# A change to a kernel

A Trainium2 kernel in raw Bass. Each change is traced through the code before it is run; then its result is given, and at the end why.

## The inputs

From the reference program:

~~~python
kernel_name = 'mk_dlrm_tower_d1_rec_r8_8a80e6'
~~~

The reference program's inputs, by name, type and shape:

~~~text
r_bottom_output: float32 [2048, 128]
ids: int32 [2048, 26]
tbl_0: float32 [12500, 128]
tbl_1: float32 [125000, 128]
tbl_2: float32 [1250, 128]
tbl_3: float32 [12500, 128]
tbl_4: float32 [1250, 128]
tbl_5: float32 [12500, 128]
tbl_6: float32 [12500, 128]
tbl_7: float32 [1250, 128]
tbl_8: float32 [1250, 128]
tbl_9: float32 [1000, 128]
tbl_10: float32 [12500, 128]
tbl_11: float32 [12500, 128]
tbl_12: float32 [1250, 128]
tbl_13: float32 [1250, 128]
tbl_14: float32 [12500, 128]
tbl_15: float32 [1250, 128]
tbl_16: float32 [12500, 128]
tbl_17: float32 [1250, 128]
tbl_18: float32 [1250, 128]
tbl_19: float32 [1250, 128]
tbl_20: float32 [1250, 128]
tbl_21: float32 [1000, 128]
tbl_22: float32 [1000, 128]
tbl_23: float32 [1250, 128]
tbl_24: float32 [1000, 128]
tbl_25: float32 [1250, 128]
W_top1: float32 [479, 512]
b_top1: float32 [512]
W_top2: float32 [512, 256]
b_top2: float32 [256]
W_top3: float32 [256, 1]
~~~

## The kernel

This version passes the check below.

~~~python
import concourse.bass as bass
from concourse import mybir
from contextlib import ExitStack
import numpy as np
P = 128
BATCH = 2048
TABLES = 26
NF = TABLES + 1
TABLE_ROWS = [12500, 125000, 1250, 12500, 1250, 12500, 12500, 1250, 1250, 1000, 12500, 12500, 1250, 1250,
              12500, 1250, 12500, 1250, 1250, 1250, 1250, 1000, 1000, 1250, 1000, 1250]
HOT = [9, 21, 22, 24, 2]
COLD = [t for t in range(TABLES) if t not in HOT]
HP = 125
CUT = [TABLE_ROWS[t] // HP for t in HOT]
PARTS = 2
NHOT, NCOLD = len(HOT), len(COLD)
NR = NCOLD + 1
ORDER = [0] + [t + 1 for t in COLD] + [t + 1 for t in HOT]
ROWS = 4
SBLK = ROWS * P
HALF = SBLK // 2
NSB = BATCH // SBLK
Q = 4
GPR = P // Q
GU = 4
UNITS = GPR // GU
NJ = NF - 1
H1, H2 = 512, 256
CHUNKS = [(1, 16), (16, 22), (22, 27)]
PAIRS = [sum(range(a, b)) for a, b in CHUNKS]
NPAIR = sum(PAIRS)
JGROUPS = [list(range(j, min(j + 4, NF))) for j in range(1, NF, 4)]
FGROUPS = [list(range(f, min(f + 4, NR))) for f in range(0, NR, 4)]
def pair_rows():
    row = {}
    for i in range(NF):
        for j in range(i + 1, NF):
            row[(i, j)] = len(row)
    return [row[tuple(sorted((ORDER[i], ORDER[j])))] for j in range(1, NF) for i in range(j)]
def dlrm_tower(nc, bottom, ids, hot_ids, tables, w1, b1, w2, b2, w3, out):
    F32 = mybir.dt.float32
    F32R = mybir.dt.float32r
    I32 = mybir.dt.int32
    U32 = mybir.dt.uint32
    ALU = mybir.AluOpType
    ACT = mybir.ActivationFunctionType
    with ExitStack() as ctx:
        def sb(name, shape, dt=F32):
            return ctx.enter_context(nc.sbuf_tensor(name, shape, dt))
        def psum(name, shape):
            return ctx.enter_context(nc.psum_tensor(name, shape, F32))
        def sem(name):
            return ctx.enter_context(nc.semaphore(name))
        idx_all = sb("idx_all", [P, NSB, ROWS, NCOLD], U32)
        idx_cur = sb("idx_cur", [P, ROWS, NCOLD], U32)
        rows = sb("rows", [P, ROWS, NR, P])
        hot_hi = [sb(f"hot_hi_{n}", [HP, CUT[n], P], F32R) for n in range(NHOT)]
        hot_lo = [sb(f"hot_lo_{n}", [HP, CUT[n], P], F32R) for n in range(NHOT)]
        hot_idf = sb("hot_idf", [P, NSB, HALF], F32R)
        onehot = sb("onehot", [HP, 2, PARTS, max(CUT) // PARTS, HALF], F32R)
        rowid = {c: sb(f"rowid_{c}", [HP, c]) for c in sorted(set(CUT))}
        embT = sb("embT", [P, 2, P, 32])
        botT = sb("botT", [P, SBLK])
        gram = sb("gram", [P, ROWS * GPR, NJ])
        wide = sb("wide", [P, H1 // P * SBLK])
        zT = sb("zT", [P, len(CHUNKS), SBLK])
        zrow = wide[:, 0:NPAIR * Q].rearrange("p (n q) -> p n q", q=Q)
        h1T = wide[:].rearrange("p (o b) -> p o b", o=H1 // P)
        h2T = zT[:, 0:H2 // P, :]
        yrow = sb("yrow", [1, SBLK])
        w1_sb = sb("w1_sb", [P, len(CHUNKS) + 1, H1])
        w2_sb = sb("w2_sb", [P, H1 // P, H2])
        w3_sb = sb("w3_sb", [P, H2 // P])
        b1_sb = sb("b1_sb", [P, H1 // P])
        b2_sb = sb("b2_sb", [P, H2 // P])
        ident = sb("ident", [P, P])
        identR = sb("identR", [P, P], F32R)
        perm = sb("perm", [P, 32, Q])
        gram_flat = gram[:].rearrange("p g j -> p (g j)")
        narrow, broad = 8 * P, 10 * P
        staging = [gram_flat[0:HP, 0:narrow], gram_flat[0:HP, narrow:2 * narrow], gram_flat[0:HP, 2 * narrow:3 * narrow],
                   wide[0:HP, 0:narrow],
                   gram_flat[0:HP, 0:broad], gram_flat[0:HP, broad:2 * broad], wide[0:HP, 0:broad]][:NHOT]
        stage_after = [0, 0, 0, 0, 2, 3, 4]
        hot_int = zT[:].rearrange("p c b -> p (c b)").bitcast(I32)[0:2 * NHOT, 0:NSB * HALF]
        featP = psum("featP", [P, 2, 4, P])
        gramP = psum("gramP", [P, 2, 512])
        idsP = psum("idsP", [P, 2, 2, HALF])
        postP = psum("postP", [P, 2, 512])
        ids_in = sem("ids_in")
        hot_ids_in = sem("hot_ids_in")
        table_in = [sem(f"table_in_{n}") for n in range(NHOT)]
        weights_in = sem("weights_in")
        hi_ready = sem("hi_ready")
        lo_ready = sem("lo_ready")
        ident_zero = sem("ident_zero")
        ident_ready = sem("ident_ready")
        rowid_ready = sem("rowid_ready")
        idf_zero = sem("idf_zero")
        consts_ready = sem("consts_ready")
        idx_ready = sem("idx_ready")
        gathers_begun = sem("gathers_begun")
        rows_in = [[sem(f"rows_in_{r}_{g}") for g in range(len(FGROUPS))] for r in range(ROWS)]
        bottom_in = [sem(f"bottom_in_{r}") for r in range(ROWS)]
        rows_used = [sem(f"rows_used_{r}") for r in range(ROWS)]
        onehot_ready = sem("onehot_ready")
        onehot_used = sem("onehot_used")
        ids_full = [sem(f"ids_full_{b}") for b in range(2)]
        feat_full = [sem(f"feat_full_{b}") for b in range(2)]
        feat_free = [sem(f"feat_free_{b}") for b in range(2)]
        gram_full = [sem(f"gram_full_{b}") for b in range(2)]
        gram_free = [sem(f"gram_free_{b}") for b in range(2)]
        post_full = [sem(f"post_full_{b}") for b in range(2)]
        post_free = [sem(f"post_free_{b}") for b in range(2)]
        y_stored = sem("y_stored")
        y_free = sem("y_free")
        bottom_t = bottom.rearrange("(t p) d -> t p d", p=P)
        NWEIGHTS = 8
        def order(h, more):
            first, second = 2 * h, 2 * h + 1
            mine, next_ones = [[("rows", r, g) for g in range(len(FGROUPS))] for r in (first, second)]
            uses = [("hot", h, 0)]
            for n in range(1, NHOT):
                uses += [("hot", h, n)] + mine[:1]
                mine = mine[1:]
            uses += mine
            if more:
                uses.append(next_ones.pop(0))
            for u in range(UNITS):
                uses.append(("gram", first, u))
                if more and u >= 2 and next_ones:
                    uses.append(next_ones.pop(0))
            uses += next_ones
            return uses + [("gram", second, u) for u in range(UNITS)]
        FEAT = [x for h in range(2) for x in order(h, True) if x[0] != "gram"]
        HOT_OF = [[("hot", h, n) for n in range(NHOT)] for h in range(2)]
        GRAM = [("gram", r, u) for r in range(ROWS) for u in range(UNITS)]
        IDS = [(h, v) for h in range(2) for v in range((NHOT + 1) // 2)]
        POST = ([("pairs", c) for c in range(len(JGROUPS))] + [("pairsT", c) for c in range(3)]
                + [("hidden1", o) for o in range(H1 // P)] + [("hidden2", o) for o in range(H2 // P)] + [("y", 0)])
        def used(ring, s, item):
            u = ring.index(item)
            return u % 2, s * len(ring[u % 2::2]) + u // 2
        SB_BATCHES = 2 * NHOT * PARTS
        def batch_at(h, n, k):
            return (h * NHOT + n) * PARTS + k
        def onehot_place(h, n):
            return (h * NHOT + n) % 2
        block = ctx.enter_context(nc.Block())
        @block.sync
        def _(sp):
            sp.dma_start(idx_all[:], ids.rearrange("(s r p) f -> p s r f", p=P, r=ROWS)).then_inc(ids_in, 16)
            sp.dma_start(hot_int, hot_ids).then_inc(hot_ids_in, 16)
            for r in range(ROWS):
                sp.dma_start(rows[:, r, 0, :], bottom_t[r]).then_inc(bottom_in[r], 16)
            for n, t in enumerate(HOT):
                if stage_after[n]:
                    sp.wait_ge(lo_ready, stage_after[n])
                sp.dma_start(staging[n], tables[t].rearrange("(p c) d -> p (c d)", p=HP)).then_inc(table_in[n], 16)
            n = 0
            for c, k in enumerate(PAIRS):
                sp.dma_start(w1_sb[0:k, c, :], w1[n:n + k, :]).then_inc(weights_in, 16)
                n += k
            sp.dma_start(w1_sb[:, 3, :], w1[NPAIR:NPAIR + P, :]).then_inc(weights_in, 16)
            sp.dma_start(w2_sb[:], w2.rearrange("(c p) n -> p c n", p=P)).then_inc(weights_in, 16)
            for dst, src in ((w3_sb, w3), (b1_sb, b1), (b2_sb, b2)):
                sp.dma_start(dst[:], src).then_inc(weights_in, 16)
            def store(s):
                b, n = used(POST, s, ("y", 0))
                sp.wait_ge(post_free[b], n + 2)
                where = out[:, bass.ds(s * SBLK, SBLK)]
                sp.dma_start(where, yrow[0:1, :]).then_inc(y_stored, 16)
                sp.wait_ge(y_stored, (s + 1) * 16)
                sp.sem_inc(y_free, 1)
            sp.sem_inc(y_free, 1)
            with sp.Fori(0, NSB - 1) as s:
                for r in range(ROWS):
                    sp.wait_ge(rows_used[r], s + 2)
                    sp.dma_start(rows[:, r, 0, :],
                                 bottom_t[bass.ds((s + 1) * ROWS + r, 1), :, :].rearrange("t p d -> (t p) d")
                                 ).then_inc(bottom_in[r], 16)
                store(s)
            store(NSB - 1)
            sp.wait_ge(y_stored, 16 * NSB)
        @block.gpsimd
        def _(pool):
            nc.gpsimd.memset(ident[:], 0.0).then_inc(ident_zero, 1)
            pool.wait_ge(ident_zero, 1)
            nc.gpsimd.affine_select(out=ident[:], in_=ident[:], compare_op=ALU.not_equal, fill=1.0, base=0,
                                    pattern=[[-1, P]], channel_multiplier=1).then_inc(ident_ready, 1)
            for c in rowid:
                nc.gpsimd.iota(rowid[c][:], [[1, c]], base=0, channel_multiplier=c,
                               allow_small_or_imprecise_dtypes=True).then_inc(rowid_ready, 1)
            pool.wait_ge(ids_in, 16)
            with pool.Fori(0, NSB) as s:
                for r in range(ROWS):
                    pool.wait_ge(rows_used[r], s + 1)
                    nc.gpsimd.tensor_copy(idx_cur[:, r, :],
                                          idx_all[:, bass.ds(s, 1), r, :].rearrange("p s f -> p (s f)")
                                          ).then_inc(idx_ready, 1)
                    pool.wait_ge(idx_ready, s * ROWS + (r + 1))
                    pool.sem_inc(gathers_begun, 1)
                    for k, t in enumerate(COLD):
                        nc.gpsimd.indirect_dma_start(
                            rows[:, r, k + 1, :], None, tables[t],
                            bass.IndirectOffsetOnAxis(ap=idx_cur[:, r, k:k + 1], axis=0),
                        ).then_inc(rows_in[r][(k + 1) // 4], 16)
        def copy(eng, dst, src):
            return nc.vector.tensor_copy(dst, src) if eng is nc.vector else nc.scalar.copy(dst, src)
        def copy_hot(wait, eng, s, h, n):
            b, k = used(FEAT, s, ("hot", h, n))
            wait(feat_full[b], k + 1)
            for tile in range(2):
                last = copy(eng, embT[:, tile, :, NR + n], featP[:, b, tile, :])
            last.then_inc(feat_free[b], 1)
        def copy_rows(wait, eng, s, r, g):
            b, k = used(FEAT, s, ("rows", r, g))
            wait(feat_full[b], k + 1)
            feats = FGROUPS[g]
            if g == 0:
                copy(eng, botT[:, r * P:(r + 1) * P], featP[:, b, 0, :])
            copy(eng, embT[:, r % 2, :, feats[0]:feats[-1] + 1],
                 featP[:, b, 0:len(feats), :].rearrange("p f b -> p b f")).then_inc(feat_free[b], 1)
        def copy_gram(wait, eng, s, r, u):
            b, k = used(GRAM, s, ("gram", r, u))
            wait(gram_full[b], k + 1)
            lo = r * GPR + GU * u
            for q in range(Q):
                last = copy(eng, gram[32 * q:32 * q + 32, lo:lo + GU, :],
                            gramP[32 * q:32 * q + 32, b, 0:GU * Q * NJ].rearrange(
                                "p (g c) -> p g c", g=GU)[:, :, q * NJ:(q + 1) * NJ])
            last.then_inc(gram_free[b], 1)
        def copy_post(wait, eng, s, kind, c):
            b, k = used(POST, s, (kind, c))
            wait(post_full[b], k + 1)
            if kind == "pairs":
                for m, j in enumerate(JGROUPS[c]):
                    at = j * (j - 1) // 2
                    op = copy(eng, zrow[:, at:at + j, :].rearrange("p n q -> p (n q)"),
                              postP[:, b, m * P:m * P + Q * j])
            elif kind == "pairsT":
                n = PAIRS[c]
                op = copy(eng, zT[0:n, c, :].rearrange("p (g q) -> p g q", q=Q),
                          postP[0:n, b, :].rearrange("p (q g) -> p g q", q=Q))
            elif kind == "y":
                wait(y_free, s + 1)
                op = copy(eng, yrow[0:1, :], postP[0:1, b, :])
            else:
                dst = (h1T if kind == "hidden1" else h2T)[:, c, :]
                wait(weights_in, 16 * NWEIGHTS)
                bias = (b1_sb if kind == "hidden1" else b2_sb)[:, c:c + 1]
                if eng is nc.vector:
                    op = nc.vector.tensor_scalar(dst, postP[:, b, :], bias, 0.0, ALU.add, ALU.max)
                else:
                    op = nc.scalar.activation(dst, postP[:, b, :], ACT.Relu, bias=bias)
            op.then_inc(post_free[b], 1)
        def on_vector(item):
            return POST.index(item) % 2 == 0
        @block.vector
        def _(dve):
            wait = dve.wait_ge
            nc.vector.memset(embT[:, :, :, NF:32], 0.0).then_inc(consts_ready, 1)
            nc.vector.memset(hot_idf[:].bitcast(F32), 0.0).then_inc(idf_zero, 1)
            wait(ident_ready, 1)
            nc.vector.tensor_copy(perm[:], ident[:].rearrange("p (q i) -> p i q", q=Q)).then_inc(consts_ready, 1)
            nc.vector.tensor_copy(identR[:], ident[:]).then_inc(consts_ready, 1)
            wait(hot_ids_in, 16)
            wait(idf_zero, 1)
            nc.vector.tensor_copy(hot_idf[0:2 * NHOT, :, :].rearrange("p s b -> p (s b)"),
                                  hot_int).then_inc(consts_ready, 1)
            wait(rowid_ready, len(rowid))
            def split(n):
                wait(hi_ready, n + 1)
                nc.vector.tensor_tensor(hot_lo[n][:].rearrange("p c d -> p (c d)"), staging[n],
                                        hot_hi[n][:].bitcast(F32).rearrange("p c d -> p (c d)"),
                                        ALU.subtract).then_inc(lo_ready, 1)
            def make_onehot(s, h, n):
                b, k = used(IDS, s, (h, n // 2))
                if n % 2 == 0:
                    wait(ids_full[b], k + 1)
                m = CUT[n] // PARTS
                for k in range(PARTS):
                    wait(onehot_used, s * SB_BATCHES + (SB_BATCHES + batch_at(h, n, k) - 2 * PARTS + 1))
                    nc.vector.tensor_tensor(
                        onehot[:, onehot_place(h, n), k, 0:m, :],
                        idsP[0:HP, b, n % 2, :].unsqueeze(1).to_broadcast([HP, m, HALF]),
                        rowid[CUT[n]][:, k * m:(k + 1) * m].unsqueeze(2).to_broadcast([HP, m, HALF]),
                        ALU.is_equal).then_inc(onehot_ready, 1)
            def superblock(s, more):
                for h in range(2):
                    for n in range(2, NHOT):
                        make_onehot(s, h, n)
                    if h == 0 or more:
                        for n in range(2):
                            make_onehot(*((s, 1) if h == 0 else (s + 1, 0)), n)
                for item in POST:
                    if on_vector(item):
                        copy_post(wait, nc.vector, s, *item)
            for free in (feat_free, gram_free, post_free):
                for b in range(2):
                    dve.sem_inc(free[b], 1)
            dve.sem_inc(onehot_used, SB_BATCHES)
            for n in range(NHOT):
                split(n)
                if n < 2:
                    make_onehot(0, 0, n)
            with dve.Fori(0, NSB - 1) as s:
                superblock(s, True)
            superblock(NSB - 1, False)
        @block.scalar
        def _(act):
            wait = act.wait_ge
            for n in range(NHOT):
                wait(table_in[n], 16)
                nc.scalar.copy(hot_hi[n][:].rearrange("p c d -> p (c d)"), staging[n]).then_inc(hi_ready, 1)
            def superblock(s, more):
                for h in range(2):
                    for kind, x, y in order(h, h == 0 or more):
                        copy_of = {"hot": copy_hot, "rows": copy_rows, "gram": copy_gram}[kind]
                        copy_of(wait, nc.scalar, s, x, y)
                for item in POST:
                    if not on_vector(item):
                        copy_post(wait, nc.scalar, s, *item)
            with act.Fori(0, NSB - 1) as s:
                superblock(s, True)
            superblock(NSB - 1, False)
        @block.tensor
        def _(pe):
            wait = pe.wait_ge
            for r in range(ROWS):
                pe.sem_inc(rows_used[r], 1)
            wait(ident_ready, 1)
            wait(consts_ready, 4)
            def spread_ids(s, h, v):
                b, k = used(IDS, s, (h, v))
                for n in range(2 * v, min(2 * v + 2, NHOT)):
                    row = 2 * n + h
                    last = nc.tensor.matmul(idsP[:, b, n % 2, :], identR[:, row:row + 1].to_broadcast([P, P]),
                                            hot_idf[:, bass.ds(s, 1), :].rearrange("p s b -> p (s b)"),
                                            start=True, stop=True)
                last.then_inc(ids_full[b], 1)
            def used_last_batch(item):
                uses = [x for h in range(2) for x in order(h, True)]
                at = uses.index(item)
                return at > 0 and uses[at - 1][0] == "hot"
            def pick_hot(s, h, n):
                b, k = used(FEAT, s, ("hot", h, n))
                wait(feat_free[b], k + 1)
                acc = featP[:, b, 0:2, :].rearrange("p t b -> p (t b)")
                m = CUT[n] // PARTS
                for k in range(PARTS):
                    wait(onehot_ready, s * SB_BATCHES + (batch_at(h, n, k) + 1))
                    for c in range(m):
                        columns = onehot[:, onehot_place(h, n), k, c, :]
                        first, end = k == c == 0, k == PARTS - 1 and c == m - 1
                        hi = nc.tensor.matmul(acc, hot_hi[n][:, k * m + c, :], columns, start=first, stop=False)
                        lo = nc.tensor.matmul(acc, hot_lo[n][:, k * m + c, :], columns, start=False, stop=end)
                        if first and used_last_batch(("hot", h, n)):
                            hi.then_inc(onehot_used, 1)
                    if k < PARTS - 1:
                        lo.then_inc(onehot_used, 1)
                lo.then_inc(feat_full[b], 1)
            def transpose_rows(s, r, g):
                b, k = used(FEAT, s, ("rows", r, g))
                feats = FGROUPS[g]
                if g == 0:
                    wait(bottom_in[r], (s + 1) * 16)
                wait(rows_in[r][g], (s + 1) * (16 * sum(1 for f in feats if f > 0)))
                wait(feat_free[b], k + 1)
                for m, f in enumerate(feats):
                    last = nc.tensor.transpose(featP[:, b, m, :], rows[:, r, f, :], ident[:])
                    if m == 0 and used_last_batch(("rows", r, g)):
                        last.then_inc(onehot_used, 1)
                last.then_inc(feat_full[b], 1)
            def gram_unit(s, r, u):
                b, k = used(GRAM, s, ("gram", r, u))
                if u == 0:
                    for side in range(2):
                        its = [x for x in FEAT[side::2] if x in HOT_OF[r // 2] or x[:2] == ("rows", r)]
                        fb, fk = used(FEAT, s, its[-1])
                        wait(feat_free[fb], fk + 2)
                wait(gram_free[b], k + 1)
                for m in range(GU):
                    at = (GU * u + m) * Q
                    last = nc.tensor.matmul(gramP[:, b, m * Q * NJ:(m + 1) * Q * NJ],
                                            embT[:, r % 2, at:at + Q, :].rearrange("p b f -> p (b f)"),
                                            embT[:, r % 2, at:at + Q, 1:NF], start=True, stop=True)
                    if u == m == 0:
                        last.then_inc(rows_used[r], 1)
                last.then_inc(gram_full[b], 1)
            def begin(s, *item):
                b, k = used(POST, s, item)
                wait(post_free[b], k + 1)
                return b
            def copied(s, *item):
                b, k = used(POST, s, item)
                wait(post_free[b], k + 2)
            def tower(s):
                for item in GRAM[-2:]:
                    b, k = used(GRAM, s, item)
                    wait(gram_free[b], k + 2)
                for c, js in enumerate(JGROUPS):
                    b = begin(s, "pairs", c)
                    for m, j in enumerate(js):
                        last = nc.tensor.transpose(postP[:, b, m * P:(m + 1) * P], gram[:, :, j - 1],
                                                   perm[:].rearrange("p i q -> p (i q)"))
                    last.then_inc(post_full[b], 1)
                for item in (("pairs", len(JGROUPS) - 2), ("pairs", len(JGROUPS) - 1)):
                    copied(s, *item)
                wait(weights_in, 16 * NWEIGHTS)
                for c, n in enumerate(PAIRS):
                    b = begin(s, "pairsT", c)
                    o = sum(PAIRS[:c])
                    for q in range(Q):
                        last = nc.tensor.transpose(postP[0:n, b, q * P:(q + 1) * P], zrow[:, o:o + n, q], ident[:])
                    last.then_inc(post_full[b], 1)
                for o in range(H1 // P):
                    b = begin(s, "hidden1", o)
                    col = slice(o * P, (o + 1) * P)
                    nc.tensor.matmul(postP[:, b, :], w1_sb[:, 3, col], botT[:], start=True, stop=False)
                    for c, n in enumerate(PAIRS):
                        if o == 0:
                            copied(s, "pairsT", c)
                        last = nc.tensor.matmul(postP[:, b, :], w1_sb[0:n, c, col], zT[0:n, c, :],
                                                start=False, stop=c == 2)
                    last.then_inc(post_full[b], 1)
                for o in range(H2 // P):
                    b = begin(s, "hidden2", o)
                    for k in range(H1 // P):
                        if o == 0:
                            copied(s, "hidden1", k)
                        last = nc.tensor.matmul(postP[:, b, :], w2_sb[:, k, o * P:(o + 1) * P], h1T[:, k, :],
                                                start=k == 0, stop=k == H1 // P - 1)
                    last.then_inc(post_full[b], 1)
                b = begin(s, "y", 0)
                for k in range(H2 // P):
                    copied(s, "hidden2", k)
                    last = nc.tensor.matmul(postP[0:1, b, :], w3_sb[:, k:k + 1], h2T[:, k, :],
                                            start=k == 0, stop=k == H2 // P - 1)
                last.then_inc(post_full[b], 1)
            def superblock(s, more):
                for h in range(2):
                    for kind, x, y in order(h, h == 0 or more):
                        if kind == "rows":
                            transpose_rows(s, x, y)
                        elif kind == "gram":
                            gram_unit(s, x, y)
                        else:
                            if y % 2 == 0:
                                if y + 2 < NHOT:
                                    spread_ids(s, h, y // 2 + 1)
                                elif h == 0:
                                    spread_ids(s, 1, 0)
                                elif more:
                                    spread_ids(s + 1, 0, 0)
                            if more and h == 0:
                                wait(lo_ready, y + 1)
                            pick_hot(s, h, y)
                tower(s)
            spread_ids(0, 0, 0)
            with pe.Fori(0, NSB - 1) as s:
                superblock(s, True)
            superblock(NSB - 1, False)
def kernel(**inputs):
    import concourse.bacc as _bacc
    from concourse import mybir as _mybir
    from concourse.bass_utils import run_bass_kernel_spmd as _run
    nc = _bacc.Bacc("TRN2", target_bir_lowering=False, num_devices=1)
    arrays = {}
    def dram(name, a):
        a = np.ascontiguousarray(a)
        arrays[name] = a
        return nc.dram_tensor(name, a.shape, _mybir.dt.from_np(a.dtype), kind="ExternalInput").ap()
    def columns(name):
        return np.asarray(inputs[name]).reshape(-1, P).T
    w1 = np.asarray(inputs["W_top1"])
    order = pair_rows() + list(range(NPAIR, w1.shape[0]))
    all_ids = np.asarray(inputs["ids"])
    hot_ids = all_ids[:, HOT].reshape(NSB, 2, HALF, NHOT).transpose(3, 1, 0, 2).reshape(2 * NHOT, NSB * HALF)
    bottom = dram("bottom", inputs["r_bottom_output"])
    ids = dram("ids", np.ascontiguousarray(all_ids[:, COLD]).view(np.uint32))
    hot = dram("hot_ids", hot_ids)
    tables = [dram(f"table_{t}", inputs[f"tbl_{t}"]) for t in range(TABLES)]
    w = [dram("w1", w1[order]), dram("b1", columns("b_top1")), dram("w2", inputs["W_top2"]),
         dram("b2", columns("b_top2")), dram("w3", columns("W_top3"))]
    out = nc.dram_tensor("y", (1, BATCH), _mybir.dt.float32, kind="ExternalOutput").ap()
    dlrm_tower(nc, bottom, ids, hot, tables, *w, out)
    r = _run(nc, [arrays], core_ids=[0])
    return r.results[0]["y"].reshape(BATCH, 1)
~~~

## The check

Each version is built for the chip and then run in the instruction-level simulator with its race detector on. The run must end, and the outputs must be finite and agree with the reference within bounds. A version can fail by a data race, a semaphore race, a deadlock, NaN or inf, wrong values, a read of memory that it has not written, or a refusal by the build. The simulator fills memory that was never written with NaN and refuses most reads of bytes that still belong to an earlier tile. The race detector takes semaphore waits and drains, with what follows from them, as order. Queue order serves between TensorE's matmuls and transposes, except in the row-tile case below; on another engine it does not order a compute instruction's write after an earlier compute instruction's read, whatever the distance. It also counts as data races, when nothing orders them, two engines on one PSUM bank and 32-partition quadrant, reads included; two matmuls from different row tiles of one tiling mode into one bank and quadrant; and two Pool instructions in which different Q7 cores both read or both write the same 16 partitions, the cores being counted from each operand's start partition. A wait on an engine's compute instruction covers its earlier compute instructions. Most reads of SBUF or PSUM bytes last written under another tensor's name are refused, padding included.

## Change 1, to the kernel above

~~~diff
--- before.py
+++ after.py
@@ -26,17 +26,22 @@
 UNITS = GPR // GU
 NJ = NF - 1
 H1, H2 = 512, 256
-CHUNKS = [(1, 16), (16, 22), (22, 27)]
-PAIRS = [sum(range(a, b)) for a, b in CHUNKS]
-NPAIR = sum(PAIRS)
-JGROUPS = [list(range(j, min(j + 4, NF))) for j in range(1, NF, 4)]
+SLOTS = [(m, i) for m in range(NJ // 2) for i in range(2 * m + 2)]
+NSLOT = len(SLOTS)
+REST = NSLOT - P
+REST_AT = 64
+MGROUPS = [list(range(m, min(m + 4, NJ // 2))) for m in range(0, NJ // 2, 4)]
+W1_PARTS = 4
 FGROUPS = [list(range(f, min(f + 4, NR))) for f in range(0, NR, 4)]
-def pair_rows():
+def w1_rows():
     row = {}
     for i in range(NF):
         for j in range(i + 1, NF):
             row[(i, j)] = len(row)
-    return [row[tuple(sorted((ORDER[i], ORDER[j])))] for j in range(1, NF) for i in range(j)]
+    of = [[row.get(tuple(sorted((ORDER[i], ORDER[2 * m + 1 + k]))), -1) for m, i in SLOTS] for k in range(2)]
+    gap = [-1] * (REST_AT - REST)
+    rest = of[0][P:] + gap + of[1][P:] + gap
+    return [of[0][:P], of[1][:P], rest, [len(row) + d for d in range(P)]]
 def dlrm_tower(nc, bottom, ids, hot_ids, tables, w1, b1, w2, b2, w3, out):
     F32 = mybir.dt.float32
     F32R = mybir.dt.float32r
@@ -60,15 +65,14 @@
         onehot = sb("onehot", [HP, 2, PARTS, max(CUT) // PARTS, HALF], F32R)
         rowid = {c: sb(f"rowid_{c}", [HP, c]) for c in sorted(set(CUT))}
         embT = sb("embT", [P, 2, P, 32])
-        botT = sb("botT", [P, SBLK])
-        gram = sb("gram", [P, ROWS * GPR, NJ])
-        wide = sb("wide", [P, H1 // P * SBLK])
-        zT = sb("zT", [P, len(CHUNKS), SBLK])
-        zrow = wide[:, 0:NPAIR * Q].rearrange("p (n q) -> p n q", q=Q)
-        h1T = wide[:].rearrange("p (o b) -> p o b", o=H1 // P)
-        h2T = zT[:, 0:H2 // P, :]
-        yrow = sb("yrow", [1, SBLK])
-        w1_sb = sb("w1_sb", [P, len(CHUNKS) + 1, H1])
+        botT = sb("botT", [P, HALF])
+        gram = sb("gram", [P, NJ, 2 * GPR])
+        zrow = sb("zrow", [P, 2 * P, Q])
+        zT = sb("zT", [P, 3, HALF])
+        h1T = sb("h1T", [P, H1 // P, HALF])
+        h2T = sb("h2T", [P, H2 // P, HALF])
+        yrow = sb("yrow", [1, HALF])
+        w1_sb = sb("w1_sb", [P, W1_PARTS, H1])
         w2_sb = sb("w2_sb", [P, H1 // P, H2])
         w3_sb = sb("w3_sb", [P, H2 // P])
         b1_sb = sb("b1_sb", [P, H1 // P])
@@ -76,13 +80,12 @@
         ident = sb("ident", [P, P])
         identR = sb("identR", [P, P], F32R)
         perm = sb("perm", [P, 32, Q])
-        gram_flat = gram[:].rearrange("p g j -> p (g j)")
-        narrow, broad = 8 * P, 10 * P
-        staging = [gram_flat[0:HP, 0:narrow], gram_flat[0:HP, narrow:2 * narrow], gram_flat[0:HP, 2 * narrow:3 * narrow],
-                   wide[0:HP, 0:narrow],
-                   gram_flat[0:HP, 0:broad], gram_flat[0:HP, broad:2 * broad], wide[0:HP, 0:broad]][:NHOT]
-        stage_after = [0, 0, 0, 0, 2, 3, 4]
-        hot_int = zT[:].rearrange("p c b -> p (c b)").bitcast(I32)[0:2 * NHOT, 0:NSB * HALF]
+        gram_flat = gram[:].rearrange("p j g -> p (j g)")
+        staging = [gram_flat[0:HP, 0:CUT[0] * P], h1T[:].rearrange("p o b -> p (o b)")[0:HP, 0:CUT[1] * P],
+                   gram_flat[0:HP, 0:CUT[2] * P], h1T[:].rearrange("p o b -> p (o b)")[0:HP, 0:CUT[3] * P],
+                   gram_flat[0:HP, 0:CUT[4] * P]]
+        stage_after = [0, 0, 1, 2, 3]
+        hot_int = w1_sb[0:2 * NHOT, 0:NSB * HALF // H1, :].rearrange("p c n -> p (c n)").bitcast(I32)
         featP = psum("featP", [P, 2, 4, P])
         gramP = psum("gramP", [P, 2, 512])
         idsP = psum("idsP", [P, 2, 2, HALF])
@@ -115,7 +118,7 @@
         y_stored = sem("y_stored")
         y_free = sem("y_free")
         bottom_t = bottom.rearrange("(t p) d -> t p d", p=P)
-        NWEIGHTS = 8
+        NWEIGHTS = 5
         def order(h, more):
             first, second = 2 * h, 2 * h + 1
             mine, next_ones = [[("rows", r, g) for g in range(len(FGROUPS))] for r in (first, second)]
@@ -136,8 +139,9 @@
         HOT_OF = [[("hot", h, n) for n in range(NHOT)] for h in range(2)]
         GRAM = [("gram", r, u) for r in range(ROWS) for u in range(UNITS)]
         IDS = [(h, v) for h in range(2) for v in range((NHOT + 1) // 2)]
-        POST = ([("pairs", c) for c in range(len(JGROUPS))] + [("pairsT", c) for c in range(3)]
-                + [("hidden1", o) for o in range(H1 // P)] + [("hidden2", o) for o in range(H2 // P)] + [("y", 0)])
+        POST = [(h, *step) for h in range(2) for step in
+                [("pairs", c) for c in range(len(MGROUPS))] + [("pairsT", 0), ("pairsT", 1)]
+                + [("hidden1", 0), ("hidden1", 1), ("hidden2", 0), ("y", 0)]]
         def used(ring, s, item):
             u = ring.index(item)
             return u % 2, s * len(ring[u % 2::2]) + u // 2
@@ -157,31 +161,28 @@
                 if stage_after[n]:
                     sp.wait_ge(lo_ready, stage_after[n])
                 sp.dma_start(staging[n], tables[t].rearrange("(p c) d -> p (c d)", p=HP)).then_inc(table_in[n], 16)
-            n = 0
-            for c, k in enumerate(PAIRS):
-                sp.dma_start(w1_sb[0:k, c, :], w1[n:n + k, :]).then_inc(weights_in, 16)
-                n += k
-            sp.dma_start(w1_sb[:, 3, :], w1[NPAIR:NPAIR + P, :]).then_inc(weights_in, 16)
+            sp.dma_start(w1_sb[:], w1.rearrange("(c p) n -> p c n", p=P)).then_inc(weights_in, 16)
             sp.dma_start(w2_sb[:], w2.rearrange("(c p) n -> p c n", p=P)).then_inc(weights_in, 16)
             for dst, src in ((w3_sb, w3), (b1_sb, b1), (b2_sb, b2)):
                 sp.dma_start(dst[:], src).then_inc(weights_in, 16)
-            def store(s):
-                b, n = used(POST, s, ("y", 0))
+            def store(s, h):
+                b, n = used(POST, s, (h, "y", 0))
                 sp.wait_ge(post_free[b], n + 2)
-                where = out[:, bass.ds(s * SBLK, SBLK)]
-                sp.dma_start(where, yrow[0:1, :]).then_inc(y_stored, 16)
-                sp.wait_ge(y_stored, (s + 1) * 16)
+                sp.dma_start(out[:, bass.ds(s * SBLK + h * HALF, HALF)], yrow[0:1, :]).then_inc(y_stored, 16)
+                sp.wait_ge(y_stored, s * 32 + (16 * h + 16))
                 sp.sem_inc(y_free, 1)
             sp.sem_inc(y_free, 1)
             with sp.Fori(0, NSB - 1) as s:
-                for r in range(ROWS):
-                    sp.wait_ge(rows_used[r], s + 2)
-                    sp.dma_start(rows[:, r, 0, :],
-                                 bottom_t[bass.ds((s + 1) * ROWS + r, 1), :, :].rearrange("t p d -> (t p) d")
-                                 ).then_inc(bottom_in[r], 16)
-                store(s)
-            store(NSB - 1)
-            sp.wait_ge(y_stored, 16 * NSB)
+                for h in range(2):
+                    for r in (2 * h, 2 * h + 1):
+                        sp.wait_ge(rows_used[r], s + 2)
+                        sp.dma_start(rows[:, r, 0, :],
+                                     bottom_t[bass.ds((s + 1) * ROWS + r, 1), :, :].rearrange("t p d -> (t p) d")
+                                     ).then_inc(bottom_in[r], 16)
+                    store(s, h)
+            for h in range(2):
+                store(NSB - 1, h)
+            sp.wait_ge(y_stored, 2 * 16 * NSB)
         @block.gpsimd
         def _(pool):
             nc.gpsimd.memset(ident[:], 0.0).then_inc(ident_zero, 1)
@@ -218,41 +219,48 @@
             wait(feat_full[b], k + 1)
             feats = FGROUPS[g]
             if g == 0:
-                copy(eng, botT[:, r * P:(r + 1) * P], featP[:, b, 0, :])
+                copy(eng, botT[:, r % 2 * P:(r % 2 + 1) * P], featP[:, b, 0, :])
             copy(eng, embT[:, r % 2, :, feats[0]:feats[-1] + 1],
                  featP[:, b, 0:len(feats), :].rearrange("p f b -> p b f")).then_inc(feat_free[b], 1)
         def copy_gram(wait, eng, s, r, u):
             b, k = used(GRAM, s, ("gram", r, u))
             wait(gram_full[b], k + 1)
-            lo = r * GPR + GU * u
+            lo = r % 2 * GPR + GU * u
             for q in range(Q):
-                last = copy(eng, gram[32 * q:32 * q + 32, lo:lo + GU, :],
+                last = copy(eng, gram[32 * q:32 * q + 32, :, lo:lo + GU],
                             gramP[32 * q:32 * q + 32, b, 0:GU * Q * NJ].rearrange(
-                                "p (g c) -> p g c", g=GU)[:, :, q * NJ:(q + 1) * NJ])
+                                "p (g c) -> p c g", g=GU)[:, q * NJ:(q + 1) * NJ, :])
             last.then_inc(gram_free[b], 1)
-        def copy_post(wait, eng, s, kind, c):
-            b, k = used(POST, s, (kind, c))
+        def copy_post(wait, eng, s, h, kind, c):
+            b, k = used(POST, s, (h, kind, c))
             wait(post_full[b], k + 1)
             if kind == "pairs":
-                for m, j in enumerate(JGROUPS[c]):
-                    at = j * (j - 1) // 2
-                    op = copy(eng, zrow[:, at:at + j, :].rearrange("p n q -> p (n q)"),
-                              postP[:, b, m * P:m * P + Q * j])
+                for x, m in enumerate(MGROUPS[c]):
+                    at, n = SLOTS.index((m, 0)), 2 * m + 2
+                    op = copy(eng, zrow[:, at:at + n, :].rearrange("p n q -> p (n q)"),
+                              postP[:, b, x * P:x * P + Q * n])
             elif kind == "pairsT":
-                n = PAIRS[c]
-                op = copy(eng, zT[0:n, c, :].rearrange("p (g q) -> p g q", q=Q),
-                          postP[0:n, b, :].rearrange("p (q g) -> p g q", q=Q))
+                src = postP[:, b, :].rearrange("p (q k g) -> p k g q", q=Q, k=2)
+                if c == 0:
+                    op = copy(eng, zT[:, 0:2, :].rearrange("p k (g q) -> p k g q", q=Q), src)
+                else:
+                    dst = zT[:, 2, :].rearrange("p (g q) -> p g q", q=Q)
+                    for k in range(2):
+                        op = copy(eng, dst[REST_AT * k:REST_AT * (k + 1), :, :], src[0:REST_AT, k, :, :])
             elif kind == "y":
-                wait(y_free, s + 1)
-                op = copy(eng, yrow[0:1, :], postP[0:1, b, :])
+                wait(y_free, s * 2 + (h + 1))
+                op = copy(eng, yrow[0:1, :], postP[0:1, b, 0:HALF])
             else:
-                dst = (h1T if kind == "hidden1" else h2T)[:, c, :]
                 wait(weights_in, 16 * NWEIGHTS)
-                bias = (b1_sb if kind == "hidden1" else b2_sb)[:, c:c + 1]
-                if eng is nc.vector:
-                    op = nc.vector.tensor_scalar(dst, postP[:, b, :], bias, 0.0, ALU.add, ALU.max)
-                else:
-                    op = nc.scalar.activation(dst, postP[:, b, :], ACT.Relu, bias=bias)
+                for k in range(2):
+                    o = 2 * c + k
+                    dst = (h1T if kind == "hidden1" else h2T)[:, o, :]
+                    bias = (b1_sb if kind == "hidden1" else b2_sb)[:, o:o + 1]
+                    src = postP[:, b, k * HALF:(k + 1) * HALF]
+                    if eng is nc.vector:
+                        op = nc.vector.tensor_scalar(dst, src, bias, 0.0, ALU.add, ALU.max)
+                    else:
+                        op = nc.scalar.activation(dst, src, ACT.Relu, bias=bias)
             op.then_inc(post_free[b], 1)
         def on_vector(item):
             return POST.index(item) % 2 == 0
@@ -260,6 +268,7 @@
         def _(dve):
             wait = dve.wait_ge
             nc.vector.memset(embT[:, :, :, NF:32], 0.0).then_inc(consts_ready, 1)
+            nc.vector.memset(zrow[:, NSLOT:, :], 0.0).then_inc(consts_ready, 1)
             nc.vector.memset(hot_idf[:].bitcast(F32), 0.0).then_inc(idf_zero, 1)
             wait(ident_ready, 1)
             nc.vector.tensor_copy(perm[:], ident[:].rearrange("p (q i) -> p i q", q=Q)).then_inc(consts_ready, 1)
@@ -293,9 +302,9 @@
                     if h == 0 or more:
                         for n in range(2):
                             make_onehot(*((s, 1) if h == 0 else (s + 1, 0)), n)
-                for item in POST:
-                    if on_vector(item):
-                        copy_post(wait, nc.vector, s, *item)
+                    for item in POST:
+                        if item[0] == h and on_vector(item):
+                            copy_post(wait, nc.vector, s, *item)
             for free in (feat_free, gram_free, post_free):
                 for b in range(2):
                     dve.sem_inc(free[b], 1)
@@ -318,9 +327,9 @@
                     for kind, x, y in order(h, h == 0 or more):
                         copy_of = {"hot": copy_hot, "rows": copy_rows, "gram": copy_gram}[kind]
                         copy_of(wait, nc.scalar, s, x, y)
-                for item in POST:
-                    if not on_vector(item):
-                        copy_post(wait, nc.scalar, s, *item)
+                    for item in POST:
+                        if item[0] == h and not on_vector(item):
+                            copy_post(wait, nc.scalar, s, *item)
             with act.Fori(0, NSB - 1) as s:
                 superblock(s, True)
             superblock(NSB - 1, False)
@@ -330,7 +339,7 @@
             for r in range(ROWS):
                 pe.sem_inc(rows_used[r], 1)
             wait(ident_ready, 1)
-            wait(consts_ready, 4)
+            wait(consts_ready, 5)
             def spread_ids(s, h, v):
                 b, k = used(IDS, s, (h, v))
                 for n in range(2 * v, min(2 * v + 2, NHOT)):
@@ -388,54 +397,57 @@
                     if u == m == 0:
                         last.then_inc(rows_used[r], 1)
                 last.then_inc(gram_full[b], 1)
-            def begin(s, *item):
-                b, k = used(POST, s, item)
-                wait(post_free[b], k + 1)
-                return b
-            def copied(s, *item):
-                b, k = used(POST, s, item)
-                wait(post_free[b], k + 2)
-            def tower(s):
-                for item in GRAM[-2:]:
-                    b, k = used(GRAM, s, item)
+            def tower(s, h):
+                def begin(*item):
+                    b, k = used(POST, s, (h, *item))
+                    wait(post_free[b], k + 1)
+                    return b
+                def copied(*item):
+                    b, k = used(POST, s, (h, *item))
+                    wait(post_free[b], k + 2)
+                for u in (UNITS - 2, UNITS - 1):
+                    b, k = used(GRAM, s, ("gram", 2 * h + 1, u))
                     wait(gram_free[b], k + 2)
-                for c, js in enumerate(JGROUPS):
-                    b = begin(s, "pairs", c)
-                    for m, j in enumerate(js):
-                        last = nc.tensor.transpose(postP[:, b, m * P:(m + 1) * P], gram[:, :, j - 1],
+                for c, ms in enumerate(MGROUPS):
+                    b = begin("pairs", c)
+                    for x, m in enumerate(ms):
+                        last = nc.tensor.transpose(postP[:, b, x * P:(x + 1) * P],
+                                                   gram[:, 2 * m:2 * m + 2, :].rearrange("p j g -> p (j g)"),
                                                    perm[:].rearrange("p i q -> p (i q)"))
                     last.then_inc(post_full[b], 1)
-                for item in (("pairs", len(JGROUPS) - 2), ("pairs", len(JGROUPS) - 1)):
-                    copied(s, *item)
                 wait(weights_in, 16 * NWEIGHTS)
-                for c, n in enumerate(PAIRS):
-                    b = begin(s, "pairsT", c)
-                    o = sum(PAIRS[:c])
+                for c in (len(MGROUPS) - 2, len(MGROUPS) - 1):
+                    copied("pairs", c)
+                for c in range(2):
+                    b = begin("pairsT", c)
                     for q in range(Q):
-                        last = nc.tensor.transpose(postP[0:n, b, q * P:(q + 1) * P], zrow[:, o:o + n, q], ident[:])
+                        last = nc.tensor.transpose(postP[:, b, q * P:(q + 1) * P], zrow[:, c * P:(c + 1) * P, q], ident[:])
                     last.then_inc(post_full[b], 1)
-                for o in range(H1 // P):
-                    b = begin(s, "hidden1", o)
-                    col = slice(o * P, (o + 1) * P)
-                    nc.tensor.matmul(postP[:, b, :], w1_sb[:, 3, col], botT[:], start=True, stop=False)
-                    for c, n in enumerate(PAIRS):
-                        if o == 0:
-                            copied(s, "pairsT", c)
-                        last = nc.tensor.matmul(postP[:, b, :], w1_sb[0:n, c, col], zT[0:n, c, :],
-                                                start=False, stop=c == 2)
+                for c in range(2):
+                    b = begin("hidden1", c)
+                    for k in range(2):
+                        o = 2 * c + k
+                        bank = postP[:, b, k * HALF:(k + 1) * HALF]
+                        col = slice(o * P, (o + 1) * P)
+                        nc.tensor.matmul(bank, w1_sb[:, 3, col], botT[:], start=True, stop=False)
+                        for part in range(3):
+                            if o == 0 and part != 1:
+                                copied("pairsT", part // 2)
+                            last = nc.tensor.matmul(bank, w1_sb[:, part, col], zT[:, part, :],
+                                                    start=False, stop=part == 2)
                     last.then_inc(post_full[b], 1)
+                b = begin("hidden2", 0)
                 for o in range(H2 // P):
-                    b = begin(s, "hidden2", o)
                     for k in range(H1 // P):
-                        if o == 0:
-                            copied(s, "hidden1", k)
-                        last = nc.tensor.matmul(postP[:, b, :], w2_sb[:, k, o * P:(o + 1) * P], h1T[:, k, :],
-                                                start=k == 0, stop=k == H1 // P - 1)
-                    last.then_inc(post_full[b], 1)
-                b = begin(s, "y", 0)
+                        if o == 0 and k % 2 == 0:
+                            copied("hidden1", k // 2)
+                        last = nc.tensor.matmul(postP[:, b, o * HALF:(o + 1) * HALF], w2_sb[:, k, o * P:(o + 1) * P],
+                                                h1T[:, k, :], start=k == 0, stop=k == H1 // P - 1)
+                last.then_inc(post_full[b], 1)
+                b = begin("y", 0)
+                copied("hidden2", 0)
                 for k in range(H2 // P):
-                    copied(s, "hidden2", k)
-                    last = nc.tensor.matmul(postP[0:1, b, :], w3_sb[:, k:k + 1], h2T[:, k, :],
+                    last = nc.tensor.matmul(postP[0:1, b, 0:HALF], w3_sb[:, k:k + 1], h2T[:, k, :],
                                             start=k == 0, stop=k == H2 // P - 1)
                 last.then_inc(post_full[b], 1)
             def superblock(s, more):
@@ -456,7 +468,7 @@
                             if more and h == 0:
                                 wait(lo_ready, y + 1)
                             pick_hot(s, h, y)
-                tower(s)
+                    tower(s, h)
             spread_ids(0, 0, 0)
             with pe.Fori(0, NSB - 1) as s:
                 superblock(s, True)
@@ -474,14 +486,15 @@
     def columns(name):
         return np.asarray(inputs[name]).reshape(-1, P).T
     w1 = np.asarray(inputs["W_top1"])
-    order = pair_rows() + list(range(NPAIR, w1.shape[0]))
+    zero = np.zeros((1, H1), w1.dtype)
+    w1 = np.concatenate([w1[r:r + 1] if r >= 0 else zero for part in w1_rows() for r in part])
     all_ids = np.asarray(inputs["ids"])
     hot_ids = all_ids[:, HOT].reshape(NSB, 2, HALF, NHOT).transpose(3, 1, 0, 2).reshape(2 * NHOT, NSB * HALF)
     bottom = dram("bottom", inputs["r_bottom_output"])
     ids = dram("ids", np.ascontiguousarray(all_ids[:, COLD]).view(np.uint32))
     hot = dram("hot_ids", hot_ids)
     tables = [dram(f"table_{t}", inputs[f"tbl_{t}"]) for t in range(TABLES)]
-    w = [dram("w1", w1[order]), dram("b1", columns("b_top1")), dram("w2", inputs["W_top2"]),
+    w = [dram("w1", w1), dram("b1", columns("b_top1")), dram("w2", inputs["W_top2"]),
          dram("b2", columns("b_top2")), dram("w3", columns("W_top3"))]
     out = nc.dram_tensor("y", (1, BATCH), _mybir.dt.float32, kind="ExternalOutput").ap()
     dlrm_tower(nc, bottom, ids, hot, tables, *w, out)
~~~

### Trace

1. Hunks in order.
 - Constants: `SLOTS`, `NSLOT`, `REST`, `MGROUPS` and `w1_rows` replace the chunk tables.
 - Buffers: `botT`, `gram`, `zT` and `yrow` shrink to half a superblock; `wide` is gone; `zrow`, `h1T`, `h2T` become tensors.
 - Staging moves to `gram_flat` and `h1T`, `hot_int` to `w1_sb`, with a new `stage_after`.
 - `NWEIGHTS = 5`; `POST` gets a leading `h`.
 - SP: one W1 load, and a store per half.
 - Copies: `copy_rows`, `copy_gram`, `copy_post` reindexed.
 - DVE: a `zrow` memset, so the PE waits `consts_ready` 5; post copies per half on DVE and ACT.
 - PE: `tower(s, h)` per half.
 - Host: W1 rows permuted with zero rows.

2. Constants. m runs 0..12 and gives 2+4+...+26 = 182 slots, so `REST` = 54. For k=0, j=2m+1 and i=0..2m+1 includes the diagonal i=j, which `row.get(..., -1)` turns into a zero row. For k=1, j=2m+2 and every i is a real pair. 2·182−13 = 351, all pairs of 27 features, each once. The third part is 54+10+54+10 = 128 rows, so W1 has 512 rows and `"(c p) n -> p c n"` fills four parts exactly.

3. Space. Old bytes per partition: `botT` 2048, `gram` 13312, `wide` 8192, `zT` 6144, `yrow` 2048, in all 31744. New: 1024+6656+4096 (`zrow`)+3072+4096+2048+1024 = 22016. Usage falls. PSUM is untouched at eight banks.

4. Staging. The hot tables have 1000,1000,1000,1000,1250 rows, so `CUT` is 8,8,8,8,10. `gram_flat` holds 26·64 = 1664 elements against 1280 needed; `h1T` holds 1024 against 1024. Can load 2 overwrite table 0 early? It waits `lo_ready` 1, after `split(0)`, which itself waited `hi_ready` 1, so both readers are finished. Loads 3 and 4 wait 2 and 3, likewise. No cycle: `make_onehot(0,0,0)` between splits needs only `spread_ids(0,0,0)`, which depends on `consts_ready`.

5. `hot_int` in `w1_sb`. 4·256/512 = 2 parts, 10 partitions, 1024 elements. Does the W1 load overwrite it before DVE converts it? SP has passed `lo_ready` 3 by then; DVE issues the conversion before `split(0)`, and a wait on an engine's compute instruction covers its earlier compute instructions. That also orders the two DMA writes through `hot_ids_in`. Closed.

6. Later writes over staging. `copy_gram` on ACT and hidden1 writes on DVE and ACT come after the PE's `wait(lo_ready, y + 1)`, which reaches 5 in the first superblock, and then through `gram_full` or `post_full`. The same-engine write after an earlier read therefore has a semaphore path.

7. Gram layout. Source `"p (g c) -> p c g"` sliced at q·26 gives [32,26,4], matching `gram[32q.., :, lo:lo+GU]`; lo = r%2·32+4u covers 0..63. Partitions are 32q+i, i=27..31 being the zeroed `embT` columns. Every gram byte is rewritten before a tower reads it.
 The transpose of `gram[:, 2m:2m+2, :]` is 128×128; output partition is (k,g), column 4i+q. `copy_post` takes 4·(2m+2) columns into slots at `SLOTS.index((m, 0))`. Right.

8. pairsT. Transposing `zrow[:, c*P:(c+1)*P, q]` puts slots on partitions and (k,g) in columns q·128. The view `"p (q k g) -> p k g q"` is [128,2,64,4], and `zT[:, 0:2, :]` in that view has the same shape, column 4g+q. That is the batch index, r%2·128+4(4u+m)+q, agreeing with `botT` and with `out` at `s * SBLK + h * HALF`.
 For c=1, partitions 0..63 are slots 128..191; k=0 goes to `zT` partitions 0..63 and k=1 to 64..127, matching `rest`. Are slots 182..191 unwritten? `memset(zrow[:, NSLOT:, :], 0.0)` covers 182..255, and its increment is the fifth for which the PE waits: embT, zrow, perm, identR, hot_idf.
 The c=1 copy on ACT shifts 64 partitions from start 0 to start 64. The Trainium skill does not say such a shift is refused; both starts are quadrant boundaries and each side uses dim 0 only.

9. POST ring. Four `MGROUPS` plus 2+2+1+1 is 10 per half, 20 in all, ten per bank per superblock. Even indices go to DVE and bank 0, odd to ACT and bank 1, the same in both halves. For s=0,h=0, y is index 9: bank 1, k=4; SP waits 6 = 1 initial + 5 copies. For h=1: index 19, k=9, waits 11. In the middle trip s=1 these are 16 and 21; at s=3, 36 and 41. Each bank's later increments come from one engine.
 `y_free`: copies wait 1,2,3,4..., and SP increments once at the start and once per store. `y_stored` waits 16, 32, 48, ..., ending at 128 = 2·16·4. One store is in flight at a time.

10. PE accumulation. Hidden1 puts groups o=2c and 2c+1 in the two halves of one bank, sequentially. As the Trainium skill says of PSUM, a start flag clears bits across the bank but not data; the first group is complete before the second starts, so nothing is lost. Hidden2 does likewise.
 Waits: `copied("pairsT", part // 2)` at parts 0 and 2 gives 0 and 1; part 1 shares pairsT 0. Hidden2 waits hidden1 0 and 1 at k=0 and 2; y waits hidden2 0. The last two pair groups sit on opposite banks and engines, covering both copy streams.

11. Reuse between halves. Could ACT overwrite `botT` for h=1 while hidden1 of h=0 reads it? `copy_rows` waits `feat_full` from transposes the PE issues after `tower(s, 0)`; waiting on them covers the earlier matmuls. `gram`, `zrow`, `zT`, `h1T` and `h2T` follow the same pattern through `gram_full` or `post_full`. Reads of `gram` and `botT` in the tower follow the waits `gram_free` k+2 on the last two units, which cover ACT's earlier copies.

12. Deadlock between halves. DVE runs `make_onehot(s,1,0..1)` before the post copies of h=0. Batch 10 waits 27+20s, batch 13 waits 30+20s: batches 0..9 used. The last comes from the first rows transpose after hot 4, before the tower. `spread_ids(s,1,0)` is issued at y=4 of h=0, also before the tower. So DVE reaches its post copies. For h=1 with `more`, `spread_ids(s+1,0,0)` plays that part. SP's `rows_used[r]` s+2 for r=0,1 is met within h=0, before its store; h=1 is alike, and neither blocks current work.

13. Weights: w1, w2, w3, b1, b2 are five loads, and every reader waits 80. Closed.

14. Weighing. No fault emerges. The riskiest new access is `hot_int` inside `w1_sb`, closed by `sp.wait_ge(lo_ready, stage_after[n])` reaching 3; next is the partition-shifting ACT copy into `zT`, whose legality is the residual doubt. The version is expected to pass.

Verdict before the run: it passes the check (chance of passing: 88 in 100).

### Result

The version passed the check.

## Why change 1 passed

A near version failed with a data race:

~~~text
RaceCondition: Single-core race (core 0)
WRITE(rows) without proper synchronization with prior op READ(rows) which is DVE instruction #6, but this WRITE is only synchronized with DVE instructions through #0. The current op is SDMA packets on SWDGE queue 0 (qPoolDynamic) engines 0,1,2,3,4,5,6,7,8,9,10,11,12,13,14,15 (#63 on engine 0).
Prior Instruction I-483 : DVE TensorCopy wait:S[idf_zero]>=1 out=[dt.float32r@hot_idf_set:[[1024, 10], [1, 1024]]] in=[dt.int32@rows_set+8576:[[11264, 10], [1, 1024]]]  update:S[consts_ready]++1
[cut]
~~~

From that version to this one:

~~~diff
--- before.py
+++ after.py
@@ -86,5 +86,5 @@
                    gram_flat[0:HP, 0:CUT[4] * P]]
         stage_after = [0, 0, 1, 2, 3]
-        hot_int = rows[0:2 * NHOT, ROWS - 1, 1:1 + NSB * HALF // P, :].rearrange("p f d -> p (f d)").bitcast(I32)
+        hot_int = w1_sb[0:2 * NHOT, 0:NSB * HALF // H1, :].rearrange("p c n -> p (c n)").bitcast(I32)
         featP = psum("featP", [P, 2, 4, P])
         gramP = psum("gramP", [P, 2, 512])
~~~

The change moves the hot ids' landing place out of `zT`, which is now too short for them, and the new home must not be rewritten before DVE converts the ids into `hot_idf`. In this version the home is `w1_sb`, whose next writer is the W1 load. SP issues that load after the staging loop, whose last wait is `sp.wait_ge(lo_ready, stage_after[n])` with value 3. DVE issues the conversion before `split(0)`, and by the check's rule a wait on an engine's compute instruction covers its earlier compute instructions, so the load follows the read.

The near version put `hot_int` in `rows[0:2 * NHOT, ROWS - 1, 1:1 + NSB * HALF // P, :]`. The next writers there are the cold gathers of r = 3. They wait for `rows_used[r]`, which the PE grants at its start before `wait(consts_ready, 5)`, and for `ids_in` and `idx_ready`. None of these follows the conversion.

The message names that pair: the read is the DVE TensorCopy into `hot_idf` at `rows_set+8576`, and 3·22·128 + 128 = 8576. The write is on `qPoolDynamic`, synchronized with DVE only through #0. The base kernel's ids in `zT` were safe because its first `pairsT` copy followed `post_full`, behind the PE's wait on `consts_ready`.

The trace in hindsight. The forecast was right. Step 5 decided it: it names the new home, its next writer, the `lo_ready` 3 wait and the conversion issued before `split(0)`. Step 14 ranks the same access as riskiest. Recounted and agreeing: 182 slots and 351 pairs, 22016 bytes against 31744, the `post_free` waits 6, 11, 16, 21, 36 and 41, the `onehot_used` waits 27 and 30, `y_stored` 128 and `weights_in` 80. The residual doubt in steps 8 and 14, the ACT copy from PSUM partitions 0 to 63 into `zT` partitions 64 to 127, is settled for the build and simulator; a chip run was not run.

To carry over. When a start-up input borrows a buffer that is loaded later, find that buffer's next writer and check that its waits follow the borrowed bytes' last read; a free credit granted at the start, such as the PE's first `rows_used` increment, does not.
